# A change to a kernel

A Trainium2 kernel in Tile for eight cores. Each change is traced through the code before it is run; then its result is given, and at the end why.

## The inputs

From the reference program:

~~~python
kernel_name = 'mk_cond_seq_d2_seqx_r8_71e28d'
~~~

The reference program's inputs, by name, type and shape, before any split over the cores:

~~~text
x: bfloat16 [4, 256, 256]
cond_2048: bfloat16 [4, 256]
mask_1x1xSxS_ff0: bfloat16 [1, 1, 256, 256]
L0_cond_W_ada: bfloat16 [512, 256]
L0_cond_b_ada: bfloat16 [512]
L0_cond_Wq: bfloat16 [256, 256]
L0_cond_Wkd: bfloat16 [64, 256]
L0_cond_Wku: bfloat16 [64, 64]
L0_cond_Wvu: bfloat16 [64, 64]
L0_cond_Wo: bfloat16 [256, 256]
L1_cond_Wqkv: bfloat16 [768, 256]
L1_cond_q_bias: bfloat16 [256]
L1_cond_v_bias: bfloat16 [256]
L1_cond_scale_mul_log: bfloat16 [1, 16, 1, 1]
L1_cond_Wproj: bfloat16 [256, 256]
L1_cond_bproj: bfloat16 [256]
L1_cond_Wada: bfloat16 [1536, 256]
L1_cond_bada: bfloat16 [1536]
L1_cond_Wfc1: bfloat16 [1024, 256]
L1_cond_bfc1: bfloat16 [1024]
L1_cond_Wfc2: bfloat16 [256, 1024]
L1_cond_bfc2: bfloat16 [256]
~~~

## The kernel

This version passes the check below.

~~~python
import numpy as np
import ml_dtypes
from concourse import bass, mybir
from concourse.libnrt import (
    PhysicalAddress,
    get_dma_mask_from_physical,
    logical_to_physical_core_id,
)
F32 = mybir.dt.float32
BF = mybir.dt.bfloat16
H16 = mybir.dt.float16
ACT = mybir.ActivationFunctionType
ALU = mybir.AluOpType
AX = mybir.AxisListType
NEG = -1.0e30
PAIR = ("core_a", "core_b")
def input_shard_spec():
    return {
        "x": (PAIR, None, None),
        "cond_2048": (PAIR, None),
        "mask_1x1xSxS_ff0": (None, None, "hbm", None),
        "L0_cond_Wq": ("hbm", None),
        "L0_cond_Wku": ("hbm", None),
        "L0_cond_Wvu": ("hbm", None),
    }
def _consts():
    bf = ml_dtypes.bfloat16
    idx = np.arange(256)
    blk = idx // 128
    masked = ((np.abs(idx[None] - idx[:, None]) > 32) & ~((idx % 64 == 0)[None])) | (
        blk[None] > blk[:, None]
    )
    m = np.where(masked, NEG, 0.0).astype(np.float32)
    eye = np.eye(128, dtype=np.float32)
    r16 = np.zeros((16, 16), np.float32)
    for d in range(8):
        r16[d + 8, d] = -1.0
        r16[d, d + 8] = 1.0
    rot = np.kron(np.eye(8, dtype=np.float32), r16)
    m0 = m[0:128, 0:128]
    m1 = m[128:256, :]
    m1s = np.concatenate([m1[:, 96:256], m1[:, [0, 64]]], axis=1)
    ex = np.zeros((32, 288), np.float32)
    for j in range(4):
        for e in range(2):
            g = j // 2
            c = 32 * j + 16 * e
            ex[16 * g : 16 * g + 16, c : c + 16] = 0.25 * np.eye(16)
            ex[16 * g : 16 * g + 16, 128 + c : 128 + c + 16] = 0.25 * r16
    ex[:, 256:288] = np.eye(32)
    exp = np.zeros((128, 288), np.float32)
    exp[:32] = ex
    on = np.zeros((128, 64), np.float32)
    on[:, 0:16] = 1.0
    on[:, 48:64] = 1.0
    bo = np.kron(np.eye(8, dtype=np.float32), np.ones((16, 16), np.float32))
    even = ((np.arange(128) // 16) % 2 == 0).astype(np.float32)
    cb = np.concatenate([eye, rot, exp, on, bo, m0, m1s, m1], axis=1).astype(bf)
    freqs = 1.0 / 10000.0 ** (np.arange(0, 16, 2) / 16.0)
    ang = idx[:, None] * freqs[None, :]
    p = np.arange(128) % 8
    cos = np.cos(ang)[:, p].T
    sin = np.sin(ang)[:, p].T
    ch = np.concatenate([cos, sin, even[:, None], 1.0 - even[:, None]], axis=1).astype(np.float16)
    return cb, ch
def kernel(tc, ins, outs):
    nc = tc.nc
    cb_np, ch_np = _consts()
    cb_d = nc.inline_tensor(cb_np, name="cst_bf")
    ch_d = nc.inline_tensor(ch_np, name="cst_h")
    V, S, P, T = nc.vector, nc.scalar, nc.gpsimd, nc.tensor
    ET = mybir.EngineType
    POOL = [ET.Pool]
    ordered = {ET.PE, ET.Activation, ET.DVE, ET.Pool, ET.SP}
    with tc.sbuf_pool(name="sb", bufs=1) as sb, tc.psum_pool(name="ps", bufs=1) as ps, tc.manual_schedule(engines=ordered):
        def t(name, shape, dt):
            return sb.tile(shape, dt, name=name)
        def bank(i, name):
            return ps.tile([128, 512], F32, tag="b%d" % i, name=name)
        def bc(ap, n):
            return ap.unsqueeze(1).broadcast_to([ap.shape[0], n, ap.shape[1]])
        def mm(out, lhsT, rhs, start, stop):
            T.matmul(out, lhsT=lhsT, rhs=rhs, start=start, stop=stop, skip_group_check=True)
        S.preload_act_table_set("natural_log_exp_and_others")
        brow = t("brow", [1, 4096], BF)
        offs, pos = {}, 0
        def row(q, name):
            nonlocal pos
            n = ins[name].shape[0]
            q.dma_start(out=brow[:, pos : pos + n], in_=ins[name][:].unsqueeze(0))
            offs[name] = pos
            pos += n
        def br(name, lo, n):
            return brow[:, offs[name] + lo : offs[name] + lo + n]
        def wT(name, src, rows, cols):
            w = t(name, [128, cols // 128, rows], BF)
            nc.sync.dma_start_transpose(out=w[:], in_=src)
            return w
        CB, C0 = cb_np.shape[1], 736
        x = t("x", [128, 2, 256], BF)
        cb = t("cb", [128, CB], BF)
        wkv = t("wkv", [32, 2, 64], BF)
        wq = t("wq", [128, 256], BF)
        wkd = t("wkd", [64, 256], BF)
        cond = t("cond", [128, 2], BF)
        ch = t("ch", [128, 514], H16)
        nc.sync.dma_start(out=x[:], in_=ins["x"][0].rearrange("(t p) c -> p t c", p=128))
        nc.scalar.dma_start(out=cb[:, 0:C0], in_=cb_d[:, 0:C0])
        nc.gpsimd.dma_start(out=wkv[:, 0, :], in_=ins["L0_cond_Wku"][:, :])
        nc.gpsimd.dma_start(out=wkv[:, 1, :], in_=ins["L0_cond_Wvu"][:, :])
        nc.scalar.dma_start(out=cond[:], in_=ins["cond_2048"][0].rearrange("(k p) -> p k", p=128))
        wadaT0 = wT("wadaT0", ins["L0_cond_W_ada"][:, :], 512, 256)
        nc.scalar.dma_start(out=wkd[:], in_=ins["L0_cond_Wkd"][:, :])
        nc.scalar.dma_start(out=wq[:], in_=ins["L0_cond_Wq"][:, :])
        row(nc.sync, "L0_cond_b_ada")
        nc.sync.dma_start(out=ch[:], in_=ch_d[:, :])
        nc.gpsimd.dma_start(out=cb[:, C0:CB], in_=cb_d[:, C0:CB])
        wadaT = wT("wadaT", ins["L1_cond_Wada"][:, :], 1536, 256)
        wqkvT = wT("wqkvT", ins["L1_cond_Wqkv"][:, :], 768, 256)
        row(nc.sync, "L1_cond_bada")
        wsqT = t("wsqT", [128, 2, 2, 256], BF)
        woT, wprojT = wsqT[:, 0, :, :], wsqT[:, 1, :, :]
        wfc1T = wT("wfc1T", ins["L1_cond_Wfc1"][:, :], 1024, 256)
        wfc2T = wT("wfc2T", ins["L1_cond_Wfc2"][:, :], 256, 1024)
        for n in ("q_bias", "v_bias", "bproj", "bfc1", "bfc2"):
            row(nc.sync, "L1_cond_" + n)
        sml = t("sml", [128, 2], BF)
        for k in range(2):
            nc.gpsimd.dma_start(
                out=sml[:, k : k + 1],
                in_=ins["L1_cond_scale_mul_log"][0, 8 * k : 8 * k + 8, 0, :].broadcast_to([8, 16]),
            )
        wsq = t("wsq", [128, 2, 2, 256], BF)
        for n, name in enumerate(("L0_cond_Wo", "L1_cond_Wproj")):
            nc.gpsimd.dma_start(out=wsq[:, n, :, :], in_=ins[name].rearrange("(b p) c -> p b c", p=128))
        pid = nc.gpsimd.partition_id()
        half = pid % 2
        xo = t("xo", [128, 256], BF)
        nc.gpsimd.dma_start(out=xo[:], in_=ins["x"][0][bass.ds(half * 128, 128), :])
        amask = t("amask", [128, 256], BF)
        msrc = ins["mask_1x1xSxS_ff0"][0, 0]
        nc.gpsimd.dma_start(out=amask[:, 0:128], in_=msrc[:, bass.ds(half * 128, 128)])
        nc.gpsimd.dma_start(out=amask[:, 128:256], in_=msrc[:, bass.ds(128 - half * 128, 128)])
        o = 0
        def take(w):
            nonlocal o
            r = cb[:, o : o + w]
            o += w
            return r
        eyerot = cb[:, 0:256]
        eye = take(128)
        take(128)
        ex = take(288)
        ones = take(64)
        bones = take(128)
        m0 = take(128)
        m1s = take(162)
        m1 = take(256)
        cos, sin = ch[:, 0:256], ch[:, 256:512]
        zz = t("zz", [128, 512], BF)
        V.memset(zz[:], 0.0)
        epsc = t("epsc", [128, 2], F32)
        V.memset(epsc[:, 0:1], 1e-5)
        V.memset(epsc[:, 1:2], 1e-6)
        l20 = t("l20", [128, 1], F32)
        V.memset(l20[:], float(10.0 * np.log(2.0)))
        add0 = t("add0", [128, 4], F32)
        V.memset(add0[:, 0:2], 1.0)
        V.memset(add0[:, 2:4], 0.0)
        add1 = t("add1", [128, 8], F32)
        V.memset(add1[:, 0:4], 1.0)
        V.memset(add1[:, 4:8], 0.0)
        lneps = t("lneps", [128, 1], F32)
        V.memset(lneps[:], 1e-24)
        onr = t("onr", [1, 128], BF)
        V.memset(onr[:], 1.0)
        vp = t("vp", [128, 2, 2, 2, 32], BF)
        V.memset(vp[:], 0.0)
        vall = t("vall", [128, 2, 512], BF)
        V.memset(vall[:, 0, :], 0.0)
        kall = t("kall", [128, 2, 256], BF)
        ybuf = t("ybuf", [128, 2, 128], BF)
        gbuf = t("gbuf", [128, 8, 256], BF)
        P.memset(gbuf[:], 0.0)
        def fill(b, n):
            for _ in range(n):
                mm(b[:], zz[:, 0:128], zz[:], True, True)
        def warm(i, n, tag):
            fill(bank(i, "warm" + tag), n)
        warm(7, 8, "a")
        def stats(xin, n, eps_i, tag):
            st = t("st" + tag, [128, n, 6], F32)
            mv = t("mv" + tag, [128, n, 2], F32)
            rs = t("rs" + tag, [128, n], F32)
            for i in range(n):
                V.bn_stats(out=st[:, i, :], in_=xin(i))
            for i in range(n):
                V.bn_aggr(out=mv[:, i, :], in_=st[:, i, :])
            S.activation(out=rs[:], in_=mv[:, :, 1], func=ACT.Ln, bias=epsc[:, eps_i : eps_i + 1])
            S.activation(out=rs[:], in_=rs[:], func=ACT.Exp, scale=-0.5)
            return mv, rs
        xn = t("xn", [128, 2, 256], H16)
        eyeh = t("eyeh", [128, 128], H16)
        mv0, rs0 = stats(lambda i: x[:, i, :], 2, 0, "a")
        V.tensor_copy(out=eyeh[:], in_=eye)
        for i in range(2):
            V.tensor_scalar(out=xn[:, i, :], in0=x[:, i, :], scalar1=mv0[:, i, 0:1], scalar2=rs0[:, i : i + 1], op0=ALU.subtract, op1=ALU.mult)
        pw = bank(6, "pw")
        mm(pw[0:64, 0:256], wkv[:, 0, :], ex[0:32, 0:256], True, True)
        mm(pw[0:64, 256:288], wkv[:, 1, :], ex[0:32, 256:288], True, True)
        wkvT = t("wkvT", [64, 288], BF)
        S.copy(out=wkvT[:], in_=pw[0:64, 0:288])
        wqT = t("wqT", [128, 2, 256], BF)
        wkvE = t("wkvE", [128, 2, 288], H16)
        hT = t("hT", [128, 2, 256], H16)
        phs, pks = [], []
        for k in range(2):
            ph = bank(k, "ph%d" % k)
            for i in range(2):
                mm(ph[:, 128 * i : 128 * i + 128], xn[:, i, 128 * k : 128 * k + 128], eyeh[:], True, True)
            phs.append(ph)
        pa = bank(3, "pa")
        for i in range(4):
            for k in range(2):
                mm(pa[:, i : i + 1], wadaT0[:, k, 128 * i : 128 * i + 128], cond[:, k : k + 1], i + k == 0, False)
        for i in range(4):
            mm(pa[:, i : i + 1], br("L0_cond_b_ada", 128 * i, 128), onr[:, 0:1], False, True)
        for k in range(2):
            pk = bank((4, 2)[k], "pk%d" % k)
            mm(pk[:, 0:288], wkd[:, 128 * k : 128 * k + 128], wkvT[:], True, True)
            pks.append(pk)
        pq = bank(5, "pq")
        for k in range(2):
            mm(pq[:, 256 * k : 256 * k + 256], wq[:, 128 * k : 128 * k + 128], eyerot, True, True)
        mod0 = t("mod0", [128, 4], F32)
        V.tensor_tensor(out=mod0[:], in0=pa[:, 0:4], in1=add0[:], op=ALU.add)
        S.activation(out=hT[:, 0, :], in_=phs[0][:, 0:256], func=ACT.Identity, bias=mod0[:, 2:3], scale=mod0[:, 0:1])
        V.tensor_scalar(out=hT[:, 1, :], in0=phs[1][:, 0:256], scalar1=mod0[:, 1:2], scalar2=mod0[:, 3:4], op0=ALU.mult, op1=ALU.add)
        S.copy(out=wkvE[:, 0, :], in_=pks[0][:, 0:288])
        V.tensor_copy(out=wkvE[:, 1, :], in_=pks[1][:, 0:288])
        S.copy(out=wqT[:].rearrange("p k n -> p (k n)"), in_=pq[:])
        warm(7, 2, "a2")
        kb, rkb, qb_, rqb = bank(7, "kb"), bank(6, "rkb"), bank(5, "qb_"), bank(2, "rqb")
        for dst, w, off in ((rkb, wkvE, 128), (kb, wkvE, 0), (rqb, wqT, 128), (qb_, wqT, 0)):
            for k in range(2):
                mm(dst[:, 0:256], w[:, k, off : off + 128], hT[:, k, :], k == 0, k == 1)
        pv = bank(1, "pv")
        for i in range(2):
            for k in range(2):
                mm(pv[:, 32 * i : 32 * i + 32], hT[:, k, 128 * i : 128 * i + 128], wkvE[:, k, 256:288], k == 0, k == 1)
        bB, bA = (0, 3, 4, 1), (5, 7, 6, 2)
        sA, sB = [], []
        for j in range(4):
            b = bank(bB[j], "sB%d" % j)
            fill(b, 1 if j else 0)
            mm(b[:, 0:324], eye, bc(m1s, 2), True, False)
            sB.append(b)
        cf = t("cf", [128, 2], F32)
        V.tensor_copy(out=cf[:], in_=ch[:, 512:514])
        qk = t("qk", [128, 2, 256], H16)
        rqk = t("rqk", [128, 2, 256], H16)
        t1 = t("t1", [128, 2, 256], H16)
        t2 = t("t2", [128, 2, 256], H16)
        qe = t("qe", [128, 2, 2, 128], H16)
        S.copy(out=rqk[:, 1, :], in_=rkb[:, 0:256])
        S.copy(out=rqk[:, 0, :], in_=rqb[:, 0:256])
        for i, src in ((1, kb), (0, qb_)):
            V.tensor_tensor(out=t1[:, i, :], in0=src[:, 0:256], in1=cos, op=ALU.mult)
            V.tensor_tensor(out=t2[:, i, :], in0=rqk[:, i, :], in1=sin, op=ALU.mult)
            V.tensor_tensor(out=qk[:, i, :], in0=t1[:, i, :], in1=t2[:, i, :], op=ALU.add)
        qsrc = qk[:, 0, :].rearrange("p (t q) -> p t q", t=2)
        for e in range(2):
            V.tensor_scalar(out=qe[:, :, e, :], in0=qsrc, scalar1=cf[:, e : e + 1], scalar2=None, op0=ALU.mult)
        pvr = pv[:, 0:64].rearrange("p (t g d) -> p t g d", t=2, g=2)
        for e in range(2):
            S.copy(out=vp[:, :, :, e, 16 * e : 16 * e + 16], in_=pvr)
        sl = t("sl", [128, 2], F32)
        S.activation(out=sl[:], in_=cond[:], func=ACT.Exp, scale=-1.0)
        V.tensor_scalar(out=sl[:], in0=sl[:], scalar1=1.0, scalar2=None, op0=ALU.add)
        V.reciprocal(out=sl[:], in_=sl[:])
        slb = t("slb", [128, 2], BF)
        V.tensor_tensor(out=slb[:], in0=cond[:], in1=sl[:], op=ALU.mult)
        for j in range(4):
            b = bank(bA[j], "sA%d" % j)
            mm(b[:, 0:256], eye, bc(m0, 2), True, False)
            sA.append(b)
        for e in range(2):
            for j in range(4):
                r = slice(32 * j, 32 * j + 32)
                mm(sB[j][:, 162 * e : 162 * e + 160], qe[r, 1, e, :], qk[r, 1, 96:256], False, True)
            for j in range(4):
                r = slice(32 * j, 32 * j + 32)
                mm(sB[j][:, 162 * e + 160 : 162 * e + 162], qe[r, 1, e, :], qk[r, 1, 0:128:64], False, True)
        for e in range(2):
            for j in range(4):
                r = slice(32 * j, 32 * j + 32)
                mm(sA[j][:, 128 * e : 128 * e + 128], qe[r, 0, e, :], qk[r, 1, 0:128], False, True)
        nm = t("nm", [128, 2, 4, 2], BF)
        for j in range(4):
            V.tensor_reduce(out=nm[:, 1, j, :], in_=sB[j][:, 0:324].rearrange("p (e k) -> p e k", e=2), axis=AX.X, op=ALU.max, negate=True)
        for j in range(4):
            V.tensor_reduce(out=nm[:, 0, j, :], in_=sA[j][:, 0:256].rearrange("p (e k) -> p e k", e=2), axis=AX.X, op=ALU.max, negate=True)
        pA = t("pA", [128, 4, 256], BF)
        pB = t("pB", [128, 4, 512], BF)
        for js in ((0, 1), (2, 3)):
            tB = {}
            for j in js:
                b = bank(bB[j], "tB%d" % j)
                for k in range(2):
                    mm(b[:, 256 * k : 256 * k + 256], m1[:, 128 * k : 128 * k + 128], bc(eye, 2), k == 0, False)
                tB[j] = b
            for k in range(2):
                for j in js:
                    r = slice(32 * j, 32 * j + 32)
                    mm(tB[j][:, 256 * k : 256 * k + 256], qk[r, 1, 128 * k : 128 * k + 128], qe[r, 1, :, :], False, False)
            for j in js:
                tv = tB[j][:].rearrange("p (k e q) -> p k e q", k=2, e=2)
                for e in range(2):
                    mm(tv[:, :, e, :], nm[:, 1, j, e : e + 1].broadcast_to([128, 128]), bc(eye, 2), False, True)
                S.activation(out=pB[:, j, :], in_=tB[j][:], func=ACT.Exp)
        tA = []
        for j in range(4):
            b = bank(bA[j], "tA%d" % j)
            mm(b[:, 0:256], m0, bc(eye, 2), True, False)
            tA.append(b)
        for j in range(4):
            r = slice(32 * j, 32 * j + 32)
            mm(tA[j][:, 0:256], qk[r, 1, 0:128], qe[r, 0, :, :], False, False)
        for j in range(4):
            for e in range(2):
                mm(tA[j][:, 128 * e : 128 * e + 128], nm[:, 0, j, e : e + 1].broadcast_to([128, 128]), eye, False, True)
            S.activation(out=pA[:, j, :], in_=tA[j][:, 0:256], func=ACT.Exp)
        def normalise(dst, py, psm, rc):
            S.activation(out=rc, in_=psm, func=ACT.Ln)
            S.activation(out=rc, in_=rc, func=ACT.Exp, scale=-1.0)
            V.tensor_tensor(out=dst, in0=py, in1=rc, op=ALU.mult)
        yT = t("yT", [128, 256], BF)
        rc0 = t("rc0", [128, 256], F32)
        pyB, psB = bank(0, "pyB"), bank(3, "psB")
        for dst, wsel in ((psB, lambda k, j, e: ones[:, 32 * e : 32 * e + 32]), (pyB, lambda k, j, e: vp[:, k, j // 2, e, :])):
            for k in range(2):
                for e in range(2):
                    for j in range(4):
                        mm(dst[32 * j : 32 * j + 32, 0:128], wsel(k, j, e), pB[:, j, 256 * k + 128 * e : 256 * k + 128 * e + 128], k + e == 0, k + e == 2)
        normalise(yT[:, 128:256], pyB[:, 0:128], psB[:, 0:128], rc0[:, 128:256])
        pyA, psA = bank(4, "pyA"), bank(1, "psA")
        for dst, wsel in ((psA, lambda j, e: ones[:, 32 * e : 32 * e + 32]), (pyA, lambda j, e: vp[:, 0, j // 2, e, :])):
            for e in range(2):
                for j in range(4):
                    mm(dst[32 * j : 32 * j + 32, 0:128], wsel(j, e), pA[:, j, 128 * e : 128 * e + 128], e == 0, e == 1)
        normalise(yT[:, 0:128], pyA[:, 0:128], psA[:, 0:128], rc0[:, 0:128])
        for n, bi in ((0, 5), (1, 2)):
            b = bank(bi, "psq%d" % n)
            for k in range(2):
                for i in range(2):
                    mm(b[:, 256 * k + 128 * i : 256 * k + 128 * i + 128], wsq[:, n, i, 128 * k : 128 * k + 128], eye, True, True)
            S.copy(out=wsqT[:, n, :, :].rearrange("p k n -> p (k n)"), in_=b[:])
        pc = bank(7, "pc")
        for i in range(8):
            for k in range(2):
                mm(pc[:, i : i + 1], wadaT[:, k, 512 + 128 * i : 640 + 128 * i], slb[:, k : k + 1], i + k == 0, False)
        for i in range(8):
            mm(pc[:, i : i + 1], br("L1_cond_bada", 512 + 128 * i, 128), onr[:, 0:1], False, True)
        mod1 = t("mod1", [128, 8], F32)
        V.tensor_tensor(out=mod1[:], in0=pc[:, 0:8], in1=add1[:], op=ALU.add)
        gam = t("gam", [128, 512], F32)
        def transfer(arm, target, src, dst, sem, engines):
            dphys = logical_to_physical_core_id(target, arm.node_id_4, trn_type="TRN2")
            mask = get_dma_mask_from_physical(int(arm) % 128, dphys) & engines
            pa = PhysicalAddress.from_phys(dphys)
            return bass.RemoteDMATransfer(
                dma_engine_mask=mask,
                srcs=[src],
                dsts=[bass.Dst(dst, rid=pa.rid, pnc=pa.pnc, write_sem=sem.sem)],
            )
        wprojG = t("wprojG", [128, 2, 256], BF)
        wfc2G = t("wfc2G", [128, 8, 256], BF)
        bpg = t("bpg", [1, 512], BF)
        def rest(cc):
            for arm in tc.SwitchCoreId(POOL, n=128):
                me = arm.logical % 2
                base = arm.logical - me
                cc.remote_dma_fused(
                    [transfer(arm, base + i, yT[:, 128 * i : 128 * i + 128], ybuf[:, me, :], cc.sems[0], (0x00FF, 0xFF00)[i]) for i in range(2)]
                )
            cc.wait_inc(cc.sems[0], 16, acquire=[ybuf[:]])
            smc = t("smc", [128, 2], F32)
            V.tensor_scalar(out=smc[:], in0=sml[:], scalar1=float(np.log(np.float32(100.0))), scalar2=float(10.0 * np.log(2.0)), op0=ALU.min, op1=ALU.add)
            xb = bank(5, "xb")[:, 0:256]
            mm(xb, eye, xo[:], True, False)
            pg = bank(4, "pg")
            for k in range(2):
                mm(pg[:], slb[:, k : k + 1].broadcast_to([128, 128]), wadaT[:, k, 0:512], k == 0, False)
            for s in range(2):
                mm(xb, ybuf[:, s, :], woT[:, s, :], False, s == 1)
            mm(pg[:], onr[:], br("L1_cond_bada", 0, 512), False, True)
            def ln_T(xb, i_scale, tag, acts):
                mv, rs = stats(lambda i: xb, 1, 1, tag)
                if acts:
                    V.tensor_copy(out=gam[:], in_=pg[:])
                    P.tensor_tensor(out=wprojG[:], in0=wprojT, in1=bc(gam[:, 0:256], 2), op=ALU.mult)
                if not acts:
                    S.preload_act_table(ACT.Gelu_apprx_tanh)
                xnb = t("xnb" + tag, [128, 256], BF)
                V.tensor_scalar(out=xnb[:], in0=xb, scalar1=mv[:, 0, 0:1], scalar2=rs[:], op0=ALU.subtract, op1=ALU.mult)
                h = t("h" + tag, [128, 2, 128], BF)
                for k in range(2):
                    ph = bank((6, 7)[k], "ph%s%d" % (tag, k))
                    mm(ph[:, 0:128], xnb[:, 128 * k : 128 * k + 128], eye, True, True)
                    sc, sh = mod1[:, i_scale + k : i_scale + k + 1], mod1[:, 4 + i_scale + k : 5 + i_scale + k]
                    if k == 0 and acts:
                        S.activation(out=h[:, k, :], in_=ph[:, 0:128], func=ACT.Identity, bias=sh, scale=sc)
                    else:
                        V.tensor_scalar(out=h[:, k, :], in0=ph[:, 0:128], scalar1=sc, scalar2=sh, op0=ALU.mult, op1=ALU.add)
                return h
            pk1, pq1, pv1 = bank(0, "pk1"), bank(1, "pq1"), bank(2, "pv1")
            for i in range(2):
                mm(pq1[:, 128 * i : 128 * i + 128], br("L1_cond_q_bias", 128 * i, 128), onr[:], i == 0, False)
            mm(pv1[:, 0:256], onr[:], br("L1_cond_v_bias", 0, 256), True, False)
            warm(3, 3, "c")
            h1 = ln_T(xb, 0, "b", True)
            x1h = t("x1h", [128, 2, 256], BF)
            S.copy(out=x1h[:, 0, :], in_=xb)
            V.tensor_tensor(out=x1h[:, 1, :], in0=xb, in1=x1h[:, 0, :], op=ALU.subtract)
            for i in range(2):
                for k in range(2):
                    mm(pk1[:, 128 * i : 128 * i + 128], wqkvT[:, k, 256 + 128 * i : 384 + 128 * i], h1[:, k, :], k == 0, k == 1)
            for i in range(2):
                for k in range(2):
                    mm(pq1[:, 128 * i : 128 * i + 128], wqkvT[:, k, 128 * i : 128 + 128 * i], h1[:, k, :], False, k == 1)
            def v_proj():
                for k in range(2):
                    mm(pv1[:, 0:256], h1[:, k, :], wqkvT[:, k, 512:768], False, k == 1)
            sq = t("sq", [128, 2, 256], BF)
            rn = t("rn", [128, 2, 256], F32)
            S.activation(out=sq[:, 1, :], in_=pk1[:, 0:256], func=ACT.Square)
            S.activation(out=sq[:, 0, :], in_=pq1[:, 0:256], func=ACT.Square)
            psk, psq = bank(3, "psk"), bank(4, "psq")
            mm(psk[:, 0:256], bones, sq[:, 1, :], True, True)
            v_proj()
            mm(psq[:, 0:256], bones, sq[:, 0, :], True, True)
            def smask(key, bi):
                b = bs[key] = bank(bi, "s1_%d%d" % key)
                mm(b[:], eye, bc(amask[:], 2), True, False)
            bs = {}
            smask((0, 0), 6)
            smask((0, 1), 7)
            vv = vall[:, 0, :].rearrange("p (g e d) -> p g e d", g=8, e=2)
            for e in range(2):
                V.tensor_copy(out=vv[:, :, e, 16 * e : 16 * e + 16], in_=pv1[:, 0:256].rearrange("p (g e d) -> p g e d", g=8, e=2)[:, :, e, :])
            rq = [t("rq%d" % i, [128, 128], F32) for i in range(2)]
            V.tensor_scalar(out=rn[:, 0, :], in0=psq[:, 0:256], scalar1=1e-24, scalar2=None, op0=ALU.max)
            S.activation(out=rn[:, 1, :], in_=psk[:, 0:256], func=ACT.Ln, scale=float(2.0**20), bias=lneps[:])
            S.activation(out=rn[:, 1, :], in_=rn[:, 1, :], func=ACT.Exp, scale=-0.5, bias=l20[:])
            S.activation(out=rn[:, 0, :], in_=rn[:, 0, :], func=ACT.Ln, scale=float(2.0**20))
            for i in range(2):
                S.activation(out=rq[i][:], in_=rn[:, 0, 128 * i : 128 * i + 128], func=ACT.Exp, scale=-0.5, bias=smc[:, i : i + 1])
            V.scalar_tensor_tensor(out=kall[:, 0, :], in0=rn[:, 1, :], scalar=1e12, in1=pk1[:, 0:256], op0=ALU.min, op1=ALU.mult)
            q1 = [t("q1_%d" % i, [128, 2, 128], BF) for i in range(2)]
            for e in range(2):
                V.scalar_tensor_tensor(out=q1[0][:, e, :], in0=pq1[:, 0:128], scalar=cf[:, e : e + 1], in1=rq[0][:], op0=ALU.mult, op1=ALU.mult)
            qn = t("qn", [128, 128], BF)
            V.tensor_tensor(out=qn[:], in0=pq1[:, 128:256], in1=rq[1][:], op=ALU.mult)
            for e in range(2):
                S.activation(out=q1[1][:, e, :], in_=qn[:], func=ACT.Identity, scale=cf[:, e : e + 1])
            for key, bi in (((0, 2), 2), ((0, 3), 3), ((1, 0), 4), ((1, 3), 5), ((1, 1), 0)):
                smask(key, bi)
            for src, sem in ((kall, 1), (vall, 2)):
                for arm in tc.SwitchCoreId(POOL, n=128):
                    peer = arm.logical + 1 - 2 * (arm.logical % 2)
                    cc.remote_dma_fused([transfer(arm, peer, src[:, 0, :], src[:, 1, :], cc.sems[sem], 0xFFFF)])
            cc.wait_inc(cc.sems[1], 16, acquire=[kall[:, 1, :]])
            cc.wait_inc(cc.sems[2], 16, acquire=[vall[:, 1, :]])
            P.tensor_tensor(out=bpg[:, 0:256], in0=br("L1_cond_bproj", 0, 256), in1=gam[0:1, 0:256], op=ALU.mult)
            P.tensor_tensor(out=bpg[:, 256:512], in0=br("L1_cond_bfc2", 0, 256), in1=gam[0:1, 256:512], op=ALU.mult)
            P.tensor_tensor(out=wfc2G[:], in0=wfc2T[:], in1=bc(gam[:, 256:512], 8), op=ALU.mult)
            kv = kall[:].rearrange("p s (i n) -> p s i n", i=2)
            va = vall[:].rearrange("p s (g e d) -> p s g e d", g=8, e=2)
            nm1 = t("nm1", [128, 2, 4, 2], BF)
            pT = t("pT", [128, 2, 4, 512], BF)
            tr = {}
            def s_qk(keys):
                for e in range(2):
                    for i, j in keys:
                        r = slice(32 * j, 32 * j + 32)
                        mm(bs[i, j][:, 256 * e : 256 * e + 256], q1[i][r, e, :], kv[r, :, i, :], False, True)
            def rowmax(key):
                i, j = key
                V.tensor_reduce(out=nm1[:, i, j, :], in_=bs[key][:].rearrange("p (e k) -> p e k", e=2), axis=AX.X, op=ALU.max, negate=True)
            def t_mask(key, bi):
                b = tr[key] = bank(bi, "t1_%d%d" % key)
                for k in range(2):
                    mm(b[:, 256 * k : 256 * k + 256], amask[:, 128 * k : 128 * k + 128], bc(eye, 2), k == 0, False)
            def t_qk(keys):
                for k in range(2):
                    for i, j in keys:
                        r = slice(32 * j, 32 * j + 32)
                        mm(tr[i, j][:, 256 * k : 256 * k + 256], kv[r, k, i, :], q1[i][r, :, :], False, False)
            def t_max(key):
                i, j = key
                tv = tr[key][:].rearrange("p (k e q) -> p k e q", k=2, e=2)
                for e in range(2):
                    mm(tv[:, :, e, :], nm1[:, i, j, e : e + 1].broadcast_to([128, 128]), bc(eye, 2), False, True)
                S.activation(out=pT[:, i, j, :], in_=tr[key][:], func=ACT.Exp)
            tb = {(0, 0): 6, (0, 1): 7, (0, 2): 2, (0, 3): 3, (1, 0): 4, (1, 1): 0, (1, 2): 1, (1, 3): 5}
            s_qk([(0, j) for j in range(4)])
            smask((1, 2), 1)
            s_qk([(1, j) for j in range(4)])
            order = [(i, j) for i in range(2) for j in range(4)]
            for key in order:
                rowmax(key)
            for g in range(4):
                pair = order[2 * g : 2 * g + 2]
                for key in pair:
                    t_mask(key, tb[key])
                t_qk(pair)
                for key in pair:
                    t_max(key)
            xb2 = bank(4, "xb2")[:, 0:256]
            rc1 = t("rc1", [128, 256], F32)
            oT = t("oT", [128, 256], BF)
            for i, b0, b1 in ((0, 6, 7), (1, 2, 3)):
                py1, ps1 = bank(b0, "py1%d" % i), bank(b1, "ps1%d" % i)
                for dst, wsel in ((ps1, lambda k, j, e: ones[:, 32 * e : 32 * e + 32]), (py1, lambda k, j, e: va[:, k, 4 * i + j, e, :])):
                    for k in range(2):
                        for e in range(2):
                            for j in range(4):
                                mm(dst[32 * j : 32 * j + 32, 0:128], wsel(k, j, e), pT[:, i, j, 256 * k + 128 * e : 256 * k + 128 * e + 128], k + e == 0, k + e == 2)
                normalise(oT[:, 128 * i : 128 * i + 128], py1[:, 0:128], ps1[:, 0:128], rc1[:, 128 * i : 128 * i + 128])
            for n in range(2):
                mm(xb2, eye, x1h[:, n, :], n == 0, False)
            mm(xb2, onr[:], bpg[:, 0:256], False, False)
            for s in range(2):
                mm(xb2, oT[:, 128 * s : 128 * s + 128], wprojG[:, s, :], False, s == 1)
            pu = [bank(m, "pu%d" % m) for m in range(2)]
            for m in range(8):
                mm(pu[m // 4][:, 128 * (m % 4) : 128 * (m % 4) + 128], br("L1_cond_bfc1", 128 * m, 128), onr[:], m % 4 == 0, False)
            warm(5, 5, "e")
            h2 = ln_T(xb2, 2, "c", False)
            mm(xb2, onr[:], bpg[:, 256:512], False, False)
            u = t("u", [128, 8, 128], BF)
            def fc1(m, k):
                mm(pu[m // 4][:, 128 * (m % 4) : 128 * (m % 4) + 128], wfc1T[:, k, 128 * m : 128 * m + 128], h2[:, k, :], False, k == 1)
            for m in range(8):
                fc1(m, 0)
            for g in range(2):
                for m in range(4 * g, 4 * g + 4):
                    fc1(m, 1)
                S.activation(out=u[:, 4 * g : 4 * g + 4, :].rearrange("p m n -> p (m n)"), in_=pu[g][:], func=ACT.Gelu_apprx_tanh)
            for m in range(8):
                mm(xb2, u[:, m, :], wfc2G[:, m, :], False, m == 7)
            res = t("res", [128, 256], BF)
            S.copy(out=res[:], in_=xb2)
            halves = (slice(0, 64), slice(64, 128))
            for arm in tc.SwitchCoreId(POOL, n=256):
                rank = arm.logical % 8
                root = arm.logical - rank
                phys = [logical_to_physical_core_id(root + r, arm.node_id_4, trn_type="TRN2") for r in range(8)]
                incs = sum(bin(get_dma_mask_from_physical(p, phys[0])).count("1") for p in phys[1:])
                for g, hp in enumerate(halves):
                    if rank != 0:
                        cc.remote_dma_fused([transfer(arm, root, res[hp, :], gbuf[hp, rank, :], cc.sems[3 + g], 0xFFFF)])
                    else:
                        cc.wait_inc(cc.sems[3 + g], incs, acquire=[gbuf[hp, 1:8, :]])
            ov = outs[0][:, :, :].flatten_outer_dims().rearrange("(r p) c -> p r c", p=128)
            nc.scalar.dma_start(out=ov[:, 0, :], in_=res[:])
            nc.sync.dma_start(out=ov[halves[0], 1:8, :], in_=gbuf[halves[0], 1:8, :])
            nc.scalar.dma_start(out=ov[halves[1], 1:8, :], in_=gbuf[halves[1], 1:8, :])
        with tc.collective(replica_groups=[list(range(8))], shared_outs=[ybuf[:], kall[:, 1, :], vall[:, 1, :], gbuf[:, 1:8, :]], sems=5) as cc:
            rest(cc)
~~~

## The check

Each version is built for the chip and then run in the instruction-level simulator with its race detector on. The run must end, and the outputs must be finite and agree with the reference within bounds. A version can fail by a data race, a semaphore race, a deadlock, NaN or inf, wrong values, a read of memory that it has not written, or a refusal by the build. The simulator fills memory that was never written with NaN and refuses most reads of bytes that still belong to an earlier tile. Tile gives a tile its slot at its first write; tiles of one tag take their slots in the order in which the code first writes them, while other ready work may be reordered; a deadlock over slots is found when the kernel is built. The race detector takes semaphore waits and drains, with what follows from them, as order. Queue order serves between TensorE's matmuls and transposes, except in the row-tile case below; on another engine it does not order a compute instruction's write after an earlier compute instruction's read, whatever the distance. It also counts as data races, when nothing orders them, two engines on one PSUM bank and 32-partition quadrant, reads included; two matmuls from different row tiles of one tiling mode into one bank and quadrant; and two Pool instructions in which different Q7 cores both read or both write the same 16 partitions, the cores being counted from each operand's start partition. A wait on an engine's compute instruction covers its earlier compute instructions. Most reads of SBUF or PSUM bytes last written under another tensor's name are refused, padding included.

## Change 1, to the kernel above

~~~diff
--- before.py
+++ after.py
@@ -248,13 +248,9 @@
         for i in range(2):
             for k in range(2):
                 mm(pv[:, 32 * i : 32 * i + 32], hT[:, k, 128 * i : 128 * i + 128], wkvE[:, k, 256:288], k == 0, k == 1)
-        bB, bA = (0, 3, 4, 1), (5, 7, 6, 2)
-        sA, sB = [], []
+        sB = [bank((0, 3, 4, 6)[j], "sB%d" % j) for j in range(4)]
         for j in range(4):
-            b = bank(bB[j], "sB%d" % j)
-            fill(b, 1 if j else 0)
-            mm(b[:, 0:324], eye, bc(m1s, 2), True, False)
-            sB.append(b)
+            mm(sB[j][:, 0:324], eye, bc(m1s, 2), True, False)
         cf = t("cf", [128, 2], F32)
         V.tensor_copy(out=cf[:], in_=ch[:, 512:514])
         qk = t("qk", [128, 2, 256], H16)
@@ -280,10 +276,28 @@
         V.reciprocal(out=sl[:], in_=sl[:])
         slb = t("slb", [128, 2], BF)
         V.tensor_tensor(out=slb[:], in0=cond[:], in1=sl[:], op=ALU.mult)
-        for j in range(4):
-            b = bank(bA[j], "sA%d" % j)
-            mm(b[:, 0:256], eye, bc(m0, 2), True, False)
-            sA.append(b)
+        sA = [bank((2, 1)[n], "sA%d" % n) for n in range(2)]
+        tB, tA = {}, {}
+        def mask_tB(j, bi):
+            b = tB[j] = bank(bi, "tB%d" % j)
+            for k in range(2):
+                mm(b[:, 256 * k : 256 * k + 256], m1[:, 128 * k : 128 * k + 128], bc(eye, 2), k == 0, False)
+        for n in range(2):
+            for h in range(2):
+                mm(sA[n][:, 256 * h : 256 * h + 256], eye, bc(m0, 2), h == 0, False)
+        mask_tB(0, 7)
+        mask_tB(1, 5)
+        def qk_sA(js):
+            for e in range(2):
+                for j in js:
+                    r = slice(32 * j, 32 * j + 32)
+                    c = 256 * (j // 2) + 128 * e
+                    mm(sA[j % 2][:, c : c + 128], qe[r, 0, e, :], qk[r, 1, 0:128], False, True)
+        def qk_tB(js):
+            for k in range(2):
+                for j in js:
+                    r = slice(32 * j, 32 * j + 32)
+                    mm(tB[j][:, 256 * k : 256 * k + 256], qk[r, 1, 128 * k : 128 * k + 128], qe[r, 1, :, :], False, False)
         for e in range(2):
             for j in range(4):
                 r = slice(32 * j, 32 * j + 32)
@@ -291,38 +305,32 @@
             for j in range(4):
                 r = slice(32 * j, 32 * j + 32)
                 mm(sB[j][:, 162 * e + 160 : 162 * e + 162], qe[r, 1, e, :], qk[r, 1, 0:128:64], False, True)
-        for e in range(2):
-            for j in range(4):
-                r = slice(32 * j, 32 * j + 32)
-                mm(sA[j][:, 128 * e : 128 * e + 128], qe[r, 0, e, :], qk[r, 1, 0:128], False, True)
+        qk_sA((0, 1))
+        mm(sB[3][:, 508:512], zz[:, 0:128], zz[:, 0:4], False, True)
+        qk_tB((0, 1))
+        qk_sA((2, 3))
         nm = t("nm", [128, 2, 4, 2], BF)
         for j in range(4):
             V.tensor_reduce(out=nm[:, 1, j, :], in_=sB[j][:, 0:324].rearrange("p (e k) -> p e k", e=2), axis=AX.X, op=ALU.max, negate=True)
-        for j in range(4):
-            V.tensor_reduce(out=nm[:, 0, j, :], in_=sA[j][:, 0:256].rearrange("p (e k) -> p e k", e=2), axis=AX.X, op=ALU.max, negate=True)
+        for n in range(2):
+            V.tensor_reduce(out=nm[:, 0, n::2, :], in_=sA[n][:].rearrange("p (h e k) -> p h e k", h=2, e=2), axis=AX.X, op=ALU.max, negate=True)
         pA = t("pA", [128, 4, 256], BF)
         pB = t("pB", [128, 4, 512], BF)
-        for js in ((0, 1), (2, 3)):
-            tB = {}
-            for j in js:
-                b = bank(bB[j], "tB%d" % j)
-                for k in range(2):
-                    mm(b[:, 256 * k : 256 * k + 256], m1[:, 128 * k : 128 * k + 128], bc(eye, 2), k == 0, False)
-                tB[j] = b
-            for k in range(2):
-                for j in js:
-                    r = slice(32 * j, 32 * j + 32)
-                    mm(tB[j][:, 256 * k : 256 * k + 256], qk[r, 1, 128 * k : 128 * k + 128], qe[r, 1, :, :], False, False)
-            for j in js:
-                tv = tB[j][:].rearrange("p (k e q) -> p k e q", k=2, e=2)
-                for e in range(2):
-                    mm(tv[:, :, e, :], nm[:, 1, j, e : e + 1].broadcast_to([128, 128]), bc(eye, 2), False, True)
-                S.activation(out=pB[:, j, :], in_=tB[j][:], func=ACT.Exp)
-        tA = []
+        def max_tB(j):
+            tv = tB[j][:].rearrange("p (k e q) -> p k e q", k=2, e=2)
+            for e in range(2):
+                mm(tv[:, :, e, :], nm[:, 1, j, e : e + 1].broadcast_to([128, 128]), bc(eye, 2), False, True)
+            S.activation(out=pB[:, j, :], in_=tB[j][:], func=ACT.Exp)
+        max_tB(0)
+        mask_tB(2, 0)
+        max_tB(1)
+        mask_tB(3, 3)
+        qk_tB((2, 3))
+        max_tB(2)
+        max_tB(3)
         for j in range(4):
-            b = bank(bA[j], "tA%d" % j)
-            mm(b[:, 0:256], m0, bc(eye, 2), True, False)
-            tA.append(b)
+            tA[j] = bank((4, 6, 7, 5)[j], "tA%d" % j)
+            mm(tA[j][:, 0:256], m0, bc(eye, 2), True, False)
         for j in range(4):
             r = slice(32 * j, 32 * j + 32)
             mm(tA[j][:, 0:256], qk[r, 1, 0:128], qe[r, 0, :, :], False, False)
@@ -336,20 +344,20 @@
             V.tensor_tensor(out=dst, in0=py, in1=rc, op=ALU.mult)
         yT = t("yT", [128, 256], BF)
         rc0 = t("rc0", [128, 256], F32)
-        pyB, psB = bank(0, "pyB"), bank(3, "psB")
+        pyB, psB = bank(2, "pyB"), bank(1, "psB")
         for dst, wsel in ((psB, lambda k, j, e: ones[:, 32 * e : 32 * e + 32]), (pyB, lambda k, j, e: vp[:, k, j // 2, e, :])):
             for k in range(2):
                 for e in range(2):
                     for j in range(4):
                         mm(dst[32 * j : 32 * j + 32, 0:128], wsel(k, j, e), pB[:, j, 256 * k + 128 * e : 256 * k + 128 * e + 128], k + e == 0, k + e == 2)
         normalise(yT[:, 128:256], pyB[:, 0:128], psB[:, 0:128], rc0[:, 128:256])
-        pyA, psA = bank(4, "pyA"), bank(1, "psA")
+        pyA, psA = bank(0, "pyA"), bank(3, "psA")
         for dst, wsel in ((psA, lambda j, e: ones[:, 32 * e : 32 * e + 32]), (pyA, lambda j, e: vp[:, 0, j // 2, e, :])):
             for e in range(2):
                 for j in range(4):
                     mm(dst[32 * j : 32 * j + 32, 0:128], wsel(j, e), pA[:, j, 128 * e : 128 * e + 128], e == 0, e == 1)
         normalise(yT[:, 0:128], pyA[:, 0:128], psA[:, 0:128], rc0[:, 0:128])
-        for n, bi in ((0, 5), (1, 2)):
+        for n, bi in ((0, 5), (1, 4)):
             b = bank(bi, "psq%d" % n)
             for k in range(2):
                 for i in range(2):
@@ -388,7 +396,7 @@
             V.tensor_scalar(out=smc[:], in0=sml[:], scalar1=float(np.log(np.float32(100.0))), scalar2=float(10.0 * np.log(2.0)), op0=ALU.min, op1=ALU.add)
             xb = bank(5, "xb")[:, 0:256]
             mm(xb, eye, xo[:], True, False)
-            pg = bank(4, "pg")
+            pg = bank(6, "pg")
             for k in range(2):
                 mm(pg[:], slb[:, k : k + 1].broadcast_to([128, 128]), wadaT[:, k, 0:512], k == 0, False)
             for s in range(2):
@@ -405,7 +413,7 @@
                 V.tensor_scalar(out=xnb[:], in0=xb, scalar1=mv[:, 0, 0:1], scalar2=rs[:], op0=ALU.subtract, op1=ALU.mult)
                 h = t("h" + tag, [128, 2, 128], BF)
                 for k in range(2):
-                    ph = bank((6, 7)[k], "ph%s%d" % (tag, k))
+                    ph = bank((3, 7)[k], "ph%s%d" % (tag, k))
                     mm(ph[:, 0:128], xnb[:, 128 * k : 128 * k + 128], eye, True, True)
                     sc, sh = mod1[:, i_scale + k : i_scale + k + 1], mod1[:, 4 + i_scale + k : 5 + i_scale + k]
                     if k == 0 and acts:
@@ -417,7 +425,7 @@
             for i in range(2):
                 mm(pq1[:, 128 * i : 128 * i + 128], br("L1_cond_q_bias", 128 * i, 128), onr[:], i == 0, False)
             mm(pv1[:, 0:256], onr[:], br("L1_cond_v_bias", 0, 256), True, False)
-            warm(3, 3, "c")
+            warm(4, 3, "c")
             h1 = ln_T(xb, 0, "b", True)
             x1h = t("x1h", [128, 2, 256], BF)
             S.copy(out=x1h[:, 0, :], in_=xb)
@@ -442,7 +450,11 @@
             def smask(key, bi):
                 b = bs[key] = bank(bi, "s1_%d%d" % key)
                 mm(b[:], eye, bc(amask[:], 2), True, False)
-            bs = {}
+            def t_mask(key, bi):
+                b = tr[key] = bank(bi, "t1_%d%d" % key)
+                for k in range(2):
+                    mm(b[:, 256 * k : 256 * k + 256], amask[:, 128 * k : 128 * k + 128], bc(eye, 2), k == 0, False)
+            bs, tr = {}, {}
             smask((0, 0), 6)
             smask((0, 1), 7)
             vv = vall[:, 0, :].rearrange("p (g e d) -> p g e d", g=8, e=2)
@@ -463,8 +475,11 @@
             V.tensor_tensor(out=qn[:], in0=pq1[:, 128:256], in1=rq[1][:], op=ALU.mult)
             for e in range(2):
                 S.activation(out=q1[1][:, e, :], in_=qn[:], func=ACT.Identity, scale=cf[:, e : e + 1])
-            for key, bi in (((0, 2), 2), ((0, 3), 3), ((1, 0), 4), ((1, 3), 5), ((1, 1), 0)):
+            for key, bi in (((0, 2), 2), ((0, 3), 3), ((1, 0), 4)):
                 smask(key, bi)
+            t_mask((0, 0), 5)
+            smask((1, 1), 0)
+            t_mask((0, 1), 1)
             for src, sem in ((kall, 1), (vall, 2)):
                 for arm in tc.SwitchCoreId(POOL, n=128):
                     peer = arm.logical + 1 - 2 * (arm.logical % 2)
@@ -478,7 +493,6 @@
             va = vall[:].rearrange("p s (g e d) -> p s g e d", g=8, e=2)
             nm1 = t("nm1", [128, 2, 4, 2], BF)
             pT = t("pT", [128, 2, 4, 512], BF)
-            tr = {}
             def s_qk(keys):
                 for e in range(2):
                     for i, j in keys:
@@ -487,10 +501,6 @@
             def rowmax(key):
                 i, j = key
                 V.tensor_reduce(out=nm1[:, i, j, :], in_=bs[key][:].rearrange("p (e k) -> p e k", e=2), axis=AX.X, op=ALU.max, negate=True)
-            def t_mask(key, bi):
-                b = tr[key] = bank(bi, "t1_%d%d" % key)
-                for k in range(2):
-                    mm(b[:, 256 * k : 256 * k + 256], amask[:, 128 * k : 128 * k + 128], bc(eye, 2), k == 0, False)
             def t_qk(keys):
                 for k in range(2):
                     for i, j in keys:
@@ -502,21 +512,35 @@
                 for e in range(2):
                     mm(tv[:, :, e, :], nm1[:, i, j, e : e + 1].broadcast_to([128, 128]), bc(eye, 2), False, True)
                 S.activation(out=pT[:, i, j, :], in_=tr[key][:], func=ACT.Exp)
-            tb = {(0, 0): 6, (0, 1): 7, (0, 2): 2, (0, 3): 3, (1, 0): 4, (1, 1): 0, (1, 2): 1, (1, 3): 5}
             s_qk([(0, j) for j in range(4)])
-            smask((1, 2), 1)
-            s_qk([(1, j) for j in range(4)])
-            order = [(i, j) for i in range(2) for j in range(4)]
-            for key in order:
+            t_qk([(0, 0), (0, 1)])
+            s_qk([(1, 0), (1, 1)])
+            for key in ((0, 0), (0, 1), (0, 2), (0, 3), (1, 0), (1, 1)):
                 rowmax(key)
-            for g in range(4):
-                pair = order[2 * g : 2 * g + 2]
-                for key in pair:
-                    t_mask(key, tb[key])
-                t_qk(pair)
-                for key in pair:
-                    t_max(key)
-            xb2 = bank(4, "xb2")[:, 0:256]
+            t_max((0, 0))
+            t_mask((0, 2), 6)
+            t_max((0, 1))
+            t_mask((0, 3), 7)
+            smask((1, 2), 2)
+            t_qk([(0, 2), (0, 3)])
+            s_qk([(1, 2)])
+            rowmax((1, 2))
+            t_max((0, 2))
+            smask((1, 3), 3)
+            t_max((0, 3))
+            t_mask((1, 0), 5)
+            t_mask((1, 1), 1)
+            s_qk([(1, 3)])
+            rowmax((1, 3))
+            t_qk([(1, 0), (1, 1)])
+            t_max((1, 0))
+            t_max((1, 1))
+            t_mask((1, 2), 4)
+            t_mask((1, 3), 0)
+            t_qk([(1, 2), (1, 3)])
+            t_max((1, 2))
+            t_max((1, 3))
+            xb2 = bank(5, "xb2")[:, 0:256]
             rc1 = t("rc1", [128, 256], F32)
             oT = t("oT", [128, 256], BF)
             for i, b0, b1 in ((0, 6, 7), (1, 2, 3)):
@@ -535,7 +559,7 @@
             pu = [bank(m, "pu%d" % m) for m in range(2)]
             for m in range(8):
                 mm(pu[m // 4][:, 128 * (m % 4) : 128 * (m % 4) + 128], br("L1_cond_bfc1", 128 * m, 128), onr[:], m % 4 == 0, False)
-            warm(5, 5, "e")
+            warm(4, 4, "e")
             h2 = ln_T(xb2, 2, "c", False)
             mm(xb2, onr[:], bpg[:, 256:512], False, False)
             u = t("u", [128, 8, 128], BF)
~~~

### Trace

1. The diff, hunk by hunk.
- `sB`: banks 0,3,4,6 instead of 0,3,4,1; the `fill` calls go.
- `sA`: four tiles become two (banks 2,1), two heads per bank. The masks of `tB` 0,1 (banks 7,5) move ahead. New helpers `mask_tB`, `qk_sA`, `qk_tB`.
- The score order changes, and a 4-column `zz` matmul goes into `sB[3][:, 508:512]`. The `sA` reduction becomes 4-D. `tB` 2,3 take banks 0,3; `tA` takes 4,6,7,5.
- `pyB`/`psB` take banks 2/1, `pyA`/`psA` 0/3, `psq1` 4.
- `pg` takes bank 6, `ln_T`'s `ph` 3/7, `warm c` 4.
- `t_mask` and `tr` move up; two t masks are issued before the exchange. The layer-1 loop is unrolled with new banks. `xb2` takes 5, `warm e` 4 with 4 matmuls.

2. Slots of the first masks. In bank 6, `sB[3]` follows `rkb`, whose only reader is `S.copy(out=rqk[:, 1, :], in_=rkb[:, 0:256])`. Banks 0,3,4 follow `ph0` (read into `hT`), `pa` (into `mod0`) and `pk0` (into `wkvE`). Those readers wait on nothing that TensorE issues after the masks.
`sA[0]` in bank 2 follows `rqb`, `sA[1]` in bank 1 follows `pv` (the two `vp` copies), `tB0` in 7 follows `kb`, and `tB1` in 5 follows `qb_`. All these readers are ahead of the first `qe`/`qk` matmul and need only finished matmuls. No cycle.

3. Were the removed fills needed? Each wrote a whole bank with zeros, and the mask then wrote columns 0:324 with start set. The only reader takes `sB[j][:, 0:324]`. Mask: `bc(m1s, 2)` is 2 × 162 = 324 columns. Nothing unwritten is read.

4. Packing of `sA`. The mask has h=0 with start on columns 0:256 and h=1 without start on 256:512. The Trainium skill's PSUM page says that start clears the written bits of the whole bank, so h=1 overwrites and then sets its own bits; the later score matmuls add everywhere.
Columns: j=0 gives c=0,128 in `sA[0]`; j=1 gives the same in `sA[1]`; j=2 gives 256,384 in `sA[0]`; j=3 gives those in `sA[1]`. The reduction views 512 columns as (h, e, k) = (2,2,128) and writes `nm[:, 0, n::2, :]`, which is j = n, n+2 by e: j = n + 2h. This matches. The output is a [128,2,2] strided bf16 SBUF operand and the input a single fp32 PSUM operand, legal for VectorE.

5. Do two row tiles meet in one bank? Heads 0 and 2 use partitions 0:32 and 64:96 as contraction rows, both writing all four quadrants of bank 2; heads 1 and 3 do so in bank 1. Such a pair would be a race if only queue order stood between them.
The issue order is `qk_sA((0, 1))`, then `mm(sB[3][:, 508:512], zz[:, 0:128], zz[:, 0:4], False, True)`, then `qk_tB((0, 1))`, then `qk_sA((2, 3))`. The `zz` matmul contracts over 128 partitions, so it takes all row groups and another tiling mode. It overlaps row tile 0 as well as row tile 64, so queue order holds from head 0's writes to it and from it to head 2's. That is the same order by which every full mask precedes the row-tile scores in its bank. The TensorE page also states that matmuls start and complete in program order; the PSUM page's collision between row tiles needs them concurrent. The pair is therefore ordered through the `zz` matmul. What remains open is whether the detector follows this chain; the stated rule, queue order except across row tiles, supports it.

6. Is the `zz` matmul itself safe? `sB[3]` is live: its mask has been written and its reduction comes later. Columns 508:512 lie outside 0:324, and their bits are clear since the mask's start, so zeros are written. Its predecessors in bank 6 are head 3's scores in row tile 96, of another mode and overlapping its rows. VectorE's read of `sB[3]` must wait for it, and Tile tracks that dependency on the tile. `zz` is memset early. Harmless.

7. Other row-tile pairs. `sB[j]`, `tB[j]`, `tA[j]`, `bs[i, j]` and `tr[i, j]` each take scores from head j only, rows 32j. The max matmuls contract over 128 rows. `pyB` and its kind contract over 128 rows and differ in column tile. No further pair.

8. The tB sequence. `max_tB(0)` needs `nm[:, 1, 0]`, whose reduction needs only finished `sB[0]` scores. `mask_tB(2, 0)` takes bank 0 after that same reduction of `sB[0]`; `mask_tB(3, 3)` takes bank 3 after that of `sB[1]`. Then come `qk_tB((2, 3))` and the maxima. Each `tB` sees mask, score, max, exp. The start at k==0 is issued once per bank, and the k=1 half finds clear bits.
`tA`: bank 4 after `sB[2]` is reduced, 6 after `sB[3]`, 7 and 5 after the exps of `tB` 0 and 1. All releases come from instructions coded earlier. `tA` as a dict is indexed by j, set for 0..3 before use.

9. Rest of layer 0. `psB` in 1 and `pyB` in 2 wait for the two `sA` reductions; `psA` in 3 and `pyA` in 0 for the exps of `tB3` and `tB2`. `psq0` in 5 follows `tA3`, `psq1` in 4 follows `tA0`, `pc` in 7 follows `tA2`. Each predecessor's exp is already coded. No name `bA` or `bB` survives in the new code.

10. Start of `rest`. `xb` in 5 follows `psq0`; `pg` in 6 follows `tA1`; `pk1`, `pq1`, `pv1` in 0,1,2 follow `pyA`, `psB`, `pyB`. `warm c` in 4 follows `psq1`. `ph` takes 3 after `psA` and 7 after `pc`. Then `psk` in 3 follows `phb0`, `psq` in 4 follows `warm c`, `smask (0,0)` in 6 follows `pg`, whose reader is the `gam` copy inside `ln_T`, and (0,1) in 7 follows `phb1`. `pg` and `warm c` share no bank with a live tile.

11. Early t masks. `t_mask((0, 0), 5)` needs `xb` finished: its last readers are `x1h[:, 0, :]` and `x1h[:, 1, :]`, far above. `smask((1, 1), 0)` waits for `pk1`, last read into `kall[:, 0, :]`. `t_mask((0, 1), 1)` waits for `pq1`, last read into `qn`. None waits for the exchange, so the sends are not held up by a cycle. `bs, tr = {}, {}` precedes every call.

12. The unrolled layer-1 order, by bank.
- 6: s00, t02 after rowmax (0,0); 7: s01, t03 after rowmax (0,1).
- 2: s02, s12 after rowmax (0,2); 3: s03, s13 after rowmax (0,3).
- 5: t00, t10 after exp (0,0); 1: t01, t11 after exp (0,1).
- 4: s10, t12 after rowmax (1,0); 0: s11, t13 after rowmax (1,1).
Six rowmaxes are coded first, after `s_qk([(1, 0), (1, 1)])`, so VectorE never waits on later TensorE work. Rowmax (1,2) follows its scores, and (1,3) likewise. Every key receives score, rowmax, t mask, t score and t max exactly once.

13. Tail. `xb2` in 5 follows t10's exp and stays live to `res`; this is why `warm e` moves to 4, after t12's exp. `py1`/`ps1` take 6/7 after t02/t03 and 2/3 after s12/s13. `pu` takes 0 and 1 after t13 and t11. `ln_T` "c" takes 3 and 7 after the two `ps1` tiles, whose Ln reads precede it. Nothing else touches bank 5 before `S.copy(out=res[:], in_=xb2)`.

14. Weighing. Slots, values and coverage close; no semaphore changes. The riskiest access is the second pair of heads written into the shared `sA` banks. It is closed by the full-array `zz` matmul between the pairs, with a residue of doubt about how the detector carries order through it; a data race would be the fault if it did not. The forecast is a pass.

Verdict before the run: it passes the check (chance of passing: 82 in 100).

### Result

The version failed with a data race.

~~~text
concourse.bass_interp.WorkerRaceCondition: Worker process crashed during simulation: 1 (exit code 1), 2 (exit code 1), 3 (exit code 1), 4 (exit code 1), 5 (exit code 1), 6 (exit code 1), 7 (exit code 1), 8 (exit code 1)
Worker 1 raised bass_rust.PsumBankConflict: PSUM bank conflict (core 0): PE WRITE(sA0_293) and the earlier PE WRITE(sA0_293) both use PSUM bank 6, partitions 0-31, and nothing orders them: the earlier instruction is PE instruction #150 and engine PE is only synchronized with PE instructions through #88. PSUM collision: two Tensor Engine matmuls from different row tiles (stationary operands at SBUF partitions 0 and 64, tiling mode 32x128) write the same PSUM bank quadrant (partitions 0-127 and 0-127) without ordering. The PE array runs different row tiles of one tiling mode concurrently; on trn [cut]
Prior Instruction I-323 :  PE Matmult out=[dt.float32@sA0_293_set+128:[[512, 128], [1, 128]]] in=[dt.float16@qk_270_set+256:[[512, 32], [1, 128]], dt.float16@qe_274_set+128:[[512, 32], [1, 128]]] start_tensor_calc=False stop_tensor_calc=True tile_size=(32, 128) tile_position=(0, 0) ldweights=False  layer=timed_kernel
Current Instruction I-330 :  PE Matmult out=[dt.float32@sA0_293_set+256:[[512, 128], [1, 128]]] in=[dt.float16@qk_270_set+33024:[[512, 32], [1, 128]], dt.float16@qe_274_set+32768:[[512, 32], [1, 128]]] start_tensor_calc=False stop_tensor_calc=True tile_size=(32, 128) tile_position=(64, 0) ldweights=False  layer=timed_kernel
Prior Instruction Traceback:
File "kernel.py", line 308, in kernel
qk_sA((0, 1))
File "kernel.py", line 295, in qk_sA
mm(sA[j % 2][:, c : c + 128], qe[r, 0, e, :], qk[r, 1, 0:128], False, True)
File "kernel.py", line 83, in mm
T.matmul(out, lhsT=lhsT, rhs=rhs, start=start, stop=stop, skip_group_check=True)
~~~

## Trying a fix

Step 5 names the pair but clears it wrongly. In `sA0`, I-323 is head 0's e=1 score from row tile 0; I-330 is head 2's e=0 score from row tile 64, in the same quadrants. The earlier is PE #150, while PE is synchronized only through #88. The tile is tag `b2`; bank 6 is the message's own number. The message is cut after "on trn". The `zz` matmul supplies only queue order, which does not carry order across row tiles. The line `qk_sA((2, 3))` sets it off, for `sA[1]` too. The repair needs a PE wait on another engine that waited for later PE work. The `tA` masks in banks 7 and 5 supply it: they wait for the exps of `tB` 0 and 1, whose max matmuls follow `qk_sA((0, 1))`.

~~~diff
--- before.py
+++ after.py
@@ -309,10 +309,7 @@
         mm(sB[3][:, 508:512], zz[:, 0:128], zz[:, 0:4], False, True)
         qk_tB((0, 1))
-        qk_sA((2, 3))
         nm = t("nm", [128, 2, 4, 2], BF)
         for j in range(4):
             V.tensor_reduce(out=nm[:, 1, j, :], in_=sB[j][:, 0:324].rearrange("p (e k) -> p e k", e=2), axis=AX.X, op=ALU.max, negate=True)
-        for n in range(2):
-            V.tensor_reduce(out=nm[:, 0, n::2, :], in_=sA[n][:].rearrange("p (h e k) -> p h e k", h=2, e=2), axis=AX.X, op=ALU.max, negate=True)
         pA = t("pA", [128, 4, 256], BF)
         pB = t("pB", [128, 4, 512], BF)
@@ -332,4 +329,7 @@
             tA[j] = bank((4, 6, 7, 5)[j], "tA%d" % j)
             mm(tA[j][:, 0:256], m0, bc(eye, 2), True, False)
+        qk_sA((2, 3))
+        for n in range(2):
+            V.tensor_reduce(out=nm[:, 0, n::2, :], in_=sA[n][:].rearrange("p (h e k) -> p h e k", h=2, e=2), axis=AX.X, op=ALU.max, negate=True)
         for j in range(4):
             r = slice(32 * j, 32 * j + 32)
~~~

The exps of `tB` 0 and 1 now stand between the two pairs of heads by semaphore, in both `sA` banks. The masks `tA[2]` and `tA[3]` need only exps coded earlier, the `sA` reductions still precede the `tA` max matmuls and the reuse of banks 2 and 1, so no cycle arises. Packing and bank counts are unchanged. The remaining risk is a fault in the later layer-1 order that this one hid; its row-tile pairs all have a reader between them. Chance of passing: 88 in 100.

The patched version passed the check.

The run confirms that the patched order satisfies the detector for both `sA` banks and that no second fault was hidden; it was not run on a chip. This cures the fault by semaphore waits and keeps two heads per bank. It gives up the early place of `qk_sA((2, 3))`, which now stands behind the exps of `tB` 0 and 1. The `zz` matmul stays, but the order through the exps does not need it. The text before the patch asked for a wait on later PE work. That was too strict: a wait that covers the first pair's scores themselves, or a drain, would also count.

## Why change 1 failed

The check's stated rule decides: queue order serves between TensorE's matmuls and transposes except when different row tiles of one tiling mode write one bank and quadrant, where only semaphore waits and drains, with what follows from them, count. Before the change each head had its own `sA` bank.

For a chip: the Trainium skill's PSUM page says that concurrent writes by different row tiles to one bank collide. Whether the matmuls between would keep these apart is unclear (not run).

The trace in hindsight. Step 5 went wrong. It found the right pair and said that queue order alone would be a race, then closed with "The pair is therefore ordered through the `zz` matmul". That assumed that two queue-order links across a full-array matmul add up to an order between row tiles. Its remark that the stated rule supports the chain was false too, and step 14 repeats the error when it calls the access closed. In the failing version the first VectorE read of `sA` comes after all its scores; in the patched version PE waits for ScalarE's exps between the two pairs of heads.

Step 5 also leaned on program-order start and completion. The TensorE page lets matmuls of different row groups overlap in time within that order, so it does not exclude a collision.

Step 14 named this access, and a data race as the fault if the chain failed, but weighed it as residue. Steps 7 and 8 hold on reuse: `sB[0]` then `tB[2]` in bank 0 passes through a VectorE reduction.

To carry over. When matmuls from different row tiles of one tiling mode write one PSUM bank and quadrant, look for a semaphore wait or a drain between their writes, such as a wait on another engine that itself waited for the first write; an intervening full-array matmul on the same queue did not count here.
